# A change to a kernel

A Trainium2 kernel in raw Bass. Each change is traced through the code before it is run; then its result is given, and at the end why.

## The inputs

From the reference program:

~~~python
kernel_name = 'mk_adaln_attn_ffn_d1_seqx_r8_0d362e'
~~~

The reference program's inputs, by name, type and shape:

~~~text
x: float32 [32, 128, 128]
cond_64: float32 [32, 64]
fside_16xSxS_0: float32 [16, 128, 128]
mask_BxS_bk0: bool [32, 128]
L0_cond_wt: float32 [8, 128]
L0_cond_wg: float32 [8, 64]
L0_cond_w_gate: float32 [8, 128, 64]
L0_cond_w_up: float32 [8, 128, 64]
L0_cond_w_down: float32 [8, 64, 128]
L0_cond_sw_gate: float32 [128, 128]
L0_cond_sw_up: float32 [128, 128]
L0_cond_sw_down: float32 [128, 128]
L0_attn_ln_g: float32 [128]
L0_attn_ln_b: float32 [128]
L0_attn_in_proj_w: float32 [512, 128]
L0_attn_conv_w: float32 [256, 1, 4]
L0_attn_conv_b: float32 [256]
L0_attn_x_proj_w: float32 [40, 256]
L0_attn_dt_proj_w: float32 [256, 8]
L0_attn_dt_proj_b: float32 [256]
L0_attn_A_log: float32 [256, 16]
L0_attn_D: float32 [256]
L0_attn_out_proj_w: float32 [128, 256]
L0_cond2_g_in: float32 [128]
L0_cond2_null_attn_bias: float32 [16]
L0_cond2_Wq: float32 [128, 1024]
L0_cond2_Wkv: float32 [128, 128]
L0_cond2_Wo: float32 [1024, 128]
L0_cond2_g_out: float32 [128]
L0_ffn_router_W: float32 [128, 15]
L0_ffn_router_b: float32 [15]
L0_ffn_sW1: float32 [128, 128]
L0_ffn_sb1: float32 [128]
L0_ffn_sW2: float32 [128, 128]
L0_ffn_sb2: float32 [128]
L0_ffn_eW1: float32 [15, 128, 128]
L0_ffn_eb1: float32 [15, 128]
L0_ffn_eW2: float32 [15, 128, 128]
L0_ffn_eb2: float32 [15, 128]
~~~

## The kernel

This version passes the check below. Parts that the changes do not touch are left out, as marked.

~~~python
from contextlib import ExitStack
import concourse.bass as bass
from concourse import mybir
ALU = mybir.AluOpType
ACT = mybir.ActivationFunctionType
AX = mybir.AxisListType
F32 = mybir.dt.float32
BF16 = mybir.dt.bfloat16
U8 = mybir.dt.uint8
P = 128
GB = 4
T = GB * P
EPS = 1e-5
NEG = -1.0e30
TAPS = 4
NS = 16
NH, DH = 16, 64
EA, KA = 8, 2
ED, KD = 15, 3
DTR = 8
LEAK = 0.01
CLAMP = 30.0
WORK = 5
SENT = -1.0
# ... lines 25 to 27 left out
class Steps:
    def __init__(self, sem, names):
        self.sem, self.names, self.no, self.next = sem, names, {n: i for i, n in enumerate(names)}, 0
        assert len(self.no) == len(names)
    def done(self, name):
        assert self.names[self.next] == name, (self.names[self.next], name)
        self.next = (self.next + 1) % len(self.names)
        return self.sem, 1
    def at(self, name, g=0):
        return self.sem, g * len(self.names) + self.no[name] + 1
class WorkBanks:
    def __init__(self, uses, before=()):
# ... lines 40 to 42 left out
        self.bank = {u: (i - n) % WORK for i, u in enumerate(uses)}
# ... lines 44 to 48 left out
SHIFT = {"mix": 3, "pre": 2, "scan": 2, "att": 1, "ffn": 0}
STAGES = ("mix", "pre", "scan", "att", "ffn")
ORDER = """
# ... lines 52 to 70 left out
SCHEDULE = [tuple(item.split(".")) for item in ORDER.split()]
PV_HEADS = [(0, 6), (6, 11), (11, 16)]
# ... lines 73 to 79 stand in the diff
    "mix": {"xT": ["xT"], "lgA": ["lgA"], "cwA": ["cwA"], **{f"m{k}": [f"gate{k}", f"up{k}", f"wide{k}"] for k in range(4)},
# ... lines 81 to 83 left out
    "att": {"op": ["op"], "xn2T": ["xn2T"], **{f"q{k}": [f"q{k}"] for k in range(8)}, "k": ["k"], "v": ["v"],
            **{f"S{b}": [f"s{i}_{b}" for i in range(4)] for b in range(GB)},
            **{f"T{b}": [f"t{i}_{b}" for i in range(4)] for b in range(GB)},
            **{f"V{b}": [f"pv{i}_{b}" for i in range(3)] for b in range(GB)},
# ... lines 88 to 94 stand in the diff
    "mix": {"xT": ["xT"], "router": ["exp"], "cwA": ["cw3"], **{f"m{k}": [f"gate{k}"] for k in range(5)}, "moe": ["y"],
# ... lines 96 to 99 left out
    "att": {"norm": NORM_A, "xn2T": ["xnT"], **{f"q{k}": [f"q{k}"] for k in range(8)}, "k": ["k"], "v": ["v", "null"],
            **{f"P{b}": [f"p_{b}", f"pn_{b}"] for b in range(GB)},
            **{f"T{b}": [f"t{i}_{b}" for i in range(4)] for b in range(GB)},
# ... lines 103 to 113 stand in the diff
             **{f"d{s}": [f"drive{s + 1}"] for s in range(NS - 1)}, **{f"r{s}": [f"read{s}"] for s in range(NS)}},
# ... lines 115 to 117 left out
    "ffn": {"norm": NORM_V, "lgD": ["lg"], "router": router_steps(KD), **{f"e{e}": [f"c{e}"] for e in range(ED)}, "fin": ["out"]},
}
POOL_STEPS = {
    "pre": {"xy": ["xy"]},
# ... lines 122 to 128 stand in the diff
    return [step for st, item in SCHEDULE if st == stage for step in table[stage].get(item, [])]
# ... lines 130 to 132 left out
def mixture_block_kernel(nc, A, out):
    x, cond_64, fside, mask = A["x"], A["cond_64"], A["fside_16xSxS_0"], A["mask_BxS_bk0"]
    NB = x.shape[0]
    NG = NB // GB
    assert x.shape[1] == P and x.shape[2] == P and NB % GB == 0
    with ExitStack() as ctx:
        def sb(name, shape, dt=F32):
            return ctx.enter_context(nc.sbuf_tensor(name, shape, dt))
        def sem(name):
            return ctx.enter_context(nc.semaphore(name))
        work = [ctx.enter_context(nc.psum_tensor(f"work{i}", [P, 512], F32)) for i in range(WORK)]
        b_wide = ctx.enter_context(nc.psum_tensor("b_wide", [P, 512], F32))
        c_wide = ctx.enter_context(nc.psum_tensor("c_wide", [P, 512], F32))
        ffn_sum = ctx.enter_context(nc.psum_tensor("ffn_sum", [P, 512], F32))
        ident = sb("ident", [P, P])
        ident_bf = sb("ident_bf", [P, P], BF16)
        ones_row = sb("ones_row", [1, P])
        first_row = sb("first_row", [P, P], BF16)
# ... lines 151 to 166 stand in the diff
        cond_logits = sb("cond_logits", [P, NB, EA])
# ... lines 168 to 184 left out
        o_row = sb("o_row", [1, P])
# ... lines 186 to 204 stand in the diff
        mx = {st: sb(f"mx_{st}", [P, GB]) for st in both}
        zs = {st: sb(f"zs_{st}", [P, GB]) for st in both}
        ds_ = sb("ds_", [P, GB])
        pr = {"mix": sb("pr_mix", [P, GB, 16]), "ffn": sb("pr_ffn", [P, GB, 24])}
# ... lines 209 to 217 stand in the diff
        xy = sb("xy", [P, GB, P])
        xn_t = sb("xn_t", [P, GB, TAPS - 1 + P])
# ... lines 220 to 229 left out
        x2_n = sb("x2_n", [P, GB, P])
        x2_kept = sb("x2_kept", [P, GB, P])
# ... lines 232 to 234 left out
        v_a = sb("v_a", [P, GB, DH + 1])
        s_null = sb("s_null", [P, GB, NH])
        key_mask = sb("key_mask", [P, T], BF16)
        sc = sb("sc", [P, 2, NH, P])
# ... lines 239 to 244 left out
        a_n = sb("a_n", [P, GB, P])
        xf_t = sb("xf_t", [P, T])
# ... lines 247 to 253 stand in the diff
        null_prod = sc[:, 1, 8:16, :].rearrange("p a n -> p (a n)").rearrange("p (h d) -> p h d", h=NH)
# ... lines 255 to 259 left out
        loaded = [sem(f"loaded{i}") for i in range(3)]
        consts = sem("consts")
# ... lines 262 to 272 stand in the diff
            for name, table in (("pe", PE_STEPS), ("act", ACT_STEPS), ("dve", DVE_STEPS), ("pool", POOL_STEPS)))
        pe_mix, pe_pre, pe_scan, pe_att, pe_ffn = (pe_s[st] for st in STAGES)
        act_mix, act_pre, act_scan, act_att, act_ffn = (act_s[st] for st in STAGES)
        dve_mix, dve_pre, dve_scan, dve_att, dve_ffn = (dve_s[st] for st in STAGES)
# ... lines 277 to 285 stand in the diff
            **{u: (act_pre, u) for u in ("u0", "u1", "r0", "r1")},
            "bc": (dve_pre, "bc_r"), "d0": (dve_pre, "de0"), "d1": (dve_pre, "de1"),
            "op": (dve_att, "x2"), "xn2T": (act_att, "xnT"), **{f"q{k}": (act_att, f"q{k}") for k in range(8)},
            "k": (act_att, "k"), "v": (act_att, "null"),
# ... lines 290 to 297 stand in the diff
            return tuple(st for st in STAGES if 0 <= i + SHIFT[st] < NG)
        LOOP = (1, NG - 3)
        assert all(stages_of(i) == STAGES for i in range(*LOOP))
        banks_of = {}
        before = ()
# ... lines 303 to 317 left out
        def row(ap):
            return ap.rearrange("(a n) -> a n", a=1)
        ip = A["L0_attn_in_proj_w"]
        xp = A["L0_attn_x_proj_w"]
        wkv = A["L0_cond2_Wkv"]
# ... lines 323 to 331 stand in the diff
                (sw_up[:], A["L0_cond_sw_up"]),
# ... lines 333 to 351 left out
            -1: [
# ... lines 353 to 358 left out
                (null_v[0:DH, :], cond_64[1, :].rearrange("(p a) -> p a", a=1)),
# ... lines 360 to 372 stand in the diff
            h0 = head_at(4 * quad)
            loads[-1].append((bias[:, 4 * quad:4 * quad + 4, :], fside[h0:h0 + 7:2, :, :].rearrange("h i j -> i h j")))
            loads[-1].append((vn_row[:, DH + 4 * quad:DH + 4 * quad + 4],
                              row(A["L0_cond2_null_attn_bias"])[:, h0:h0 + 7:2]))
# ... lines 377 to 385 stand in the diff
            def setup(part):
                with nc.allow_non_contiguous_dma(reason="vectors of a value a partition, once"):
                    for p in {-3: [-3], -2: [-2, -1], -1: []}[part]:
# ... lines 389 to 411 stand in the diff
        def _(pool):
            pool.memset(ident[:], 0.0).then_inc(consts, 1)
# ... lines 414 to 419 left out
            pool.wait_ge(consts, 4)
# ... lines 421 to 427 stand in the diff
            pool.affine_select(out=bias[:], in_=bias[:], compare_op=ALU.is_ge, fill=NEG, base=0,
# ... lines 429 to 439 left out
                        pool.tensor_tensor(xy[:], x_n[:], y_n[:], ALU.add).then_inc(*pool_pre.done("xy"))
# ... lines 441 to 468 left out
        def _(act):
# ... lines 470 to 485 left out
            def setup(part):
# ... lines 487 to 494 left out
                for use, step, dst, (rows, columns) in copies[part]:
                    act.wait_ge(*pe_set.at(use))
# ... lines 497 to 514 stand in the diff
                    act.activation(x_t[:], out_of("xT")[:], copy).then_inc(*act_mix.done("xT"))
                elif item == "router":
                    act.wait_ge(*dve_mix.at("ls", g))
# ... lines 518 to 531 stand in the diff
                        act.wait_ge(*pool_pre.at("xy", g - 1))
# ... lines 533 to 631 left out
            def ffn(item, g, out_of):
# ... lines 633 to 639 left out
                elif item == "xfT":
                    act.wait_ge(*pe_ffn.at("xfT", g))
                    act.activation(xf_t[:], out_of("xfT")[:], copy, scale=g_out).then_inc(*act_ffn.done("xfT"))
                elif item == "router":
# ... lines 644 to 662 stand in the diff
            todo = {"mix": mix, "pre": pre, "scan": scan, "att": att, "ffn": ffn}
# ... lines 664 to 669 left out
        def _(dve):
            def setup(part):
                dve.wait_ge(*all_loaded(part))
# ... lines 673 to 679 stand in the diff
                    dve.tensor_tensor(idn[0:3 * n, 32:32 + n], idn[0:3 * n, 0:n], ident[0:3 * n, 2 * n:3 * n],
# ... lines 681 to 687 stand in the diff
                dve.wait_ge(*act_set.at("cond"))
# ... lines 689 to 695 left out
            def setup_last():
# ... lines 697 to 702 left out
                for quad in range(4):
                    h0 = head_at(4 * quad)
# ... lines 705 to 715 stand in the diff
                dve.wait_ge(*mine.at(f"st{GB - 1}", g))
                dve.memset(gap[:, gaps:gaps + 1], 0.0)
                for b in range(GB):
# ... lines 719 to 730 stand in the diff
                dve.wait_ge(*mine.at("mx", g))
# ... lines 732 to 744 left out
                dve.tensor_tensor(cw_[:, :, 0:E], pr_[:, :, 0:E], rest_[:, :, 0:E], ALU.subtract).then_inc(*mine.done("sel"))
# ... lines 746 to 753 left out
                dve.reciprocal(zs_[:], zs_[:]).then_inc(*mine.done("ri"))
# ... lines 755 to 768 stand in the diff
                    dve.wait_ge(*pe_mix.at("lgA", g))
                    dve.tensor_tensor(lg["mix"][:, :, 0:EA], out_of("lgA")[:, 0:GB * EA].rearrange("p (b e) -> p b e", b=GB),
                                      cond_logits[:, bass.ds(g * GB, GB), :], ALU.add).then_inc(*dve_mix.done("lg"))
                elif item == "router":
                    router("mix", g, EA, KA, 3)
# ... lines 774 to 783 stand in the diff
                                      ALU.mult).then_inc(*dve_mix.done(f"gu{k}" if k < 4 else "h4"))
                    if k < 4:
                        dve.wait_ge(*dve_mix.at(f"gu{k}", g))
                        dve.wait_ge(*pe_mix.at(f"wide{k}", g))
                        dve.tensor_tensor(hid[:, k, :], gate_s[:, k % 2, :], out_of(f"wide{k}")[:],
# ... lines 789 to 795 stand in the diff
                    dve.tensor_tensor(bc_r, out_of("bc")[0:64, :], bc3[0:64, :],
# ... lines 797 to 845 left out
            def att(item, g, out_of):
# ... lines 847 to 854 left out
                elif item == "op":
# ... lines 856 to 859 left out
                    dve.tensor_tensor(x2_n[:], out_of("op")[:].rearrange("p (b d) -> p b d", b=GB), xy[:],
# ... lines 861 to 867 stand in the diff
                                      ALU.mult).then_inc(*dve_att.done("mask"))
# ... lines 869 to 883 left out
                elif item[0] == "V":
# ... lines 885 to 889 left out
                    dve.reciprocal(den[:], den[:]).then_inc(*dve_att.done(f"rden_{b}"))
# ... lines 891 to 910 stand in the diff
                    dve.tensor_tensor(x2_kept[:], out_of("fin")[:].rearrange("p (b d) -> p b d", b=GB), x2_kept[:],
                                      ALU.add).then_inc(*dve_ffn.done("out"))
# ... lines 913 to 919 left out
        def _(pe):
# ... lines 921 to 926 left out
            def transposes(part, use, items):
                o = set_claim(part, use)
                for dst, src, n in items(o):
                    ins = pe.transpose(dst, src, ident[0:n, 0:n])
                ins.then_inc(*pe_set.done(use))
            def set_claim(part, use):
                return take(part, banks_of[part], "set", use)
            def setup(part):
# ... lines 935 to 942 stand in the diff
                              stop=True).then_inc(*pe_set.done("s_cond"))
# ... lines 944 to 955 left out
                else:
                    transposes(part, "s_out", lambda o: [(o[:, h * P:(h + 1) * P], out_n[:, h, :], P) for h in range(2)])
                    o = set_claim(part, "s_crow")
# ... lines 959 to 966 stand in the diff
                for b in range(GB):
                    ins = pe.transpose(seq(o, b), src[:, b, :], ident[:])
                return ins
            def parts_to_rows(o, parts):
                for b in range(GB):
                    ins = pe.transpose(o[:].bitcast(BF16)[:, b * P:(b + 1) * P], parts[:, b, :], ident_bf[:])
                return ins
            def product(o, lhsT, rhs):
                return pe.matmul(o[:], lhsT, rhs, start=True, stop=True)
            def mix(item, g, claim):
# ... lines 977 to 979 left out
                elif item == "lgA":
# ... lines 981 to 984 left out
                    ins.then_inc(*pe_mix.done("lgA"))
# ... lines 986 to 992 stand in the diff
                    product(claim(f"gate{k}"), w_gate[:, pair, :].rearrange("p e m -> p (e m)"),
                            x_t[:]).then_inc(*pe_mix.done(f"gate{k}"))
                    product(claim(f"up{k}"), w_up[:, pair, :].rearrange("p e m -> p (e m)"),
                            x_t[:]).then_inc(*pe_mix.done(f"up{k}"))
# ... lines 997 to 1003 stand in the diff
                elif item == "moe":
# ... lines 1005 to 1010 left out
                    ins.then_inc(*pe_mix.done("moe"))
# ... lines 1012 to 1018 stand in the diff
# ... lines 1019 to 1057 left out
            def att(item, g, claim):
                if item == "op":
# ... lines 1060 to 1065 left out
                    ins.then_inc(*pe_att.done("op"))
# ... lines 1067 to 1073 stand in the diff
                    pe.wait_ge(*act_att.at("xnT", g))
# ... lines 1075 to 1138 left out
            def ffn(item, g, claim):
                def accumulate(e):
                    pe.wait_ge(*dve_ffn.at(f"c{e}", g))
                    pe.matmul(ffn_sum[:], f_w2[:, e, :], fh[:, e % 3, :], start=False,
                              stop=(e == ED - 1)).then_inc(*pe_ffn.done(f"acc{e}"))
# ... lines 1144 to 1176 stand in the diff
# ... lines 1177 to 1205 left out
~~~

## The check

Each version is built for the chip and then run in the instruction-level simulator with its race detector on. The run must end, and the outputs must be finite and agree with the reference within bounds. A version can fail by a data race, a semaphore race, a deadlock, NaN or inf, wrong values, a read of memory that it has not written, or a refusal by the build. The simulator fills memory that was never written with NaN and refuses most reads of bytes that still belong to an earlier tile.

## Change 1, to the kernel above

~~~diff
--- before.py
+++ after.py
@@ -73,7 +73,8 @@
 FFN_EXPERTS = [f"e{e}" for e in range(ED)]
 def router_steps(k):
     return (["mx", "ls"] + [f"top{b}" for b in range(GB)] + ["cut"] + [f"rest{b}" for b in range(GB)]
-            + ["sel", "z"] + (["d", "ds"] if k == KA else []) + ["ri", "cw", "hi", "r", "mid", "lo"])
+            + ["sel", "z"] + (["d", "ds"] if k == KA else []) + ["ri", "cw"]
+            + (["hi", "r", "mid", "lo"] if k == KA else []))
 NORM_V = [f"{w}{b}" for w in ("st", "mv", "xn") for b in range(GB)]
 NORM_A = ["lnv", "rstd"]
 PE_STEPS = {
@@ -88,7 +89,7 @@
             **{f"O{b}": [f"o{i}_{b}" for i in range(2)] for b in range(GB)},
             **{f"W{b}": [f"wo_{b}"] for b in range(GB)}},
     "ffn": {"xfT": ["xfT"], "lgD": ["lgD"], "cwD": ["cwD"], "z15": ["z15"], "acc-1": ["acc-1"],
-            **{f"e{e}": [f"z{e}", f"cw{e}"] + ([f"acc{e - 1}"] if e else []) for e in range(ED)},
+            **{f"e{e}": [f"z{e}"] + ([f"acc{e - 1}"] if e else []) for e in range(ED)},
             "acc14": ["acc14"], "fin": ["fin"]},
 }
 ACT_STEPS = {
@@ -103,11 +104,11 @@
             **{f"V{b}": [f"{v}{i}_{b}" for i in range(3) for v in ("pv", "sum")] for b in range(GB)},
             **{f"O{b}": [f"o{i}_{b}" for i in range(2)] for b in range(GB)},
             **{f"W{b}": [f"wo_{b}"] for b in range(GB)}},
-    "ffn": {"keep": ["keep"], "norm": NORM_A, "xfT": ["xfT"], "router": ["exp"], "cwD": ["cw3"], "z15": ["h15"],
-            **{f"e{e}": [f"h{e}"] for e in range(ED)}, "fin": ["ff"]},
+    "ffn": {"keep": ["keep"], "norm": NORM_A, "xfT": ["xfT"], "router": ["exp"], "cwD": ["cw"], "z15": ["h15"],
+            "fin": ["ff"]},
 }
 DVE_STEPS = {
-    "mix": {"lgA": ["lg"], "router": router_steps(KA), **{f"m{k}": [f"lk{k}", f"gu{k}", f"h{k}"] for k in range(4)}, "m4": ["lk4", "h4"],
+    "mix": {"lgA": ["lg"], "router": router_steps(KA), **{f"m{k}": [f"gu{k}", f"h{k}"] for k in range(4)}, "m4": ["h4"],
             "norm": NORM_V},
     "pre": {"bc": ["bc_r", "bc_lo"], "d": ["cl0", "cl1"], "sp": ["de0", "de1", "du"]},
     "scan": {"start": ["drive0"], **{f"h{s}": [f"state{s}"] for s in range(NS)},
@@ -122,7 +123,7 @@
     "scan": {f"r{s}": [f"y{s}"] for s in range(1, NS)},
     "att": {**{f"S{b}": [f"null_{b}", f"sub_{b}"] for b in range(GB)}, **{f"V{b}": [f"on_{b}"] for b in range(GB)}},
 }
-SETUP_USES = {-3: ["s_small", "s_cond"], -2: ["s_conv0", "s_conv1", "s_res", "s_xp", "s_dt"], -1: ["s_out", "s_crow"]}
+SETUP_USES = {-3: ["s_small", "s_cond"], -2: ["s_conv0", "s_conv1", "s_res", "s_xp", "s_dt"], -1: ["s_out", "s_crow", "s_eb", "s_ebt"]}
 def first(g):
     return isinstance(g, int) and g == 0
 def in_order(table, stage):
@@ -151,16 +152,12 @@
         eps_col = sb("eps_col", [P, 1])
         sel_bc = sb("sel_bc", [96, 32], BF16)
         sel_a = sb("sel_a", [3 * EA, EA, 64], BF16)
-        sel_d = sb("sel_d", [P, ED], BF16)
         w_gate = sb("w_gate", [P, EA, 64])
         w_up = sb("w_up", [P, EA, 64])
         w_down = sb("w_down", [P, 4, P])
         sw_gate = sb("sw_gate", [P, P])
         sw_up = sb("sw_up", [P, P])
         sw_down = sb("sw_down", [P, P])
-        wt_n = sb("wt_n", [EA, P])
-        wg_n = sb("wg_n", [EA, 64])
-        cond_n = sb("cond_n", [NB, 64])
         wt_t = sb("wt_t", [P, EA])
         wg_t = sb("wg_t", [64, EA])
         cond_t = sb("cond_t", [64, NB])
@@ -186,19 +183,20 @@
         bias = sb("bias", [P, NH, P])
         mask_u8 = sb("mask_u8", [P, T], U8)
         r_w = sb("r_w", [P, ED])
-        r_b = sb("r_b", [1, ED])
+        r_b = sb("r_b", [P, ED])
         f_w1 = sb("f_w1", [P, ED, P])
         f_w2 = sb("f_w2", [P, ED, P])
         fs_w1 = sb("fs_w1", [P, P])
         fs_w2 = sb("fs_w2", [P, P])
         f_b1 = sb("f_b1", [P, ED])
-        eb2_p = sb("eb2_p", [3 * ED, 3, P], BF16)
+        f_nb1 = sb("f_nb1", [P, ED])
+        eb2_s = sb("eb2_s", [ED, P])
         x_n = sb("x_n", [P, GB, P])
         x_t = sb("x_t", [P, T])
         stats = {st: sb(f"stats_{st}", [P, GB, 6]) for st in ("mix", "att", "ffn")}
         mv = {st: sb(f"mv_{st}", [P, GB, 2]) for st in ("mix", "att", "ffn")}
         rstd = {st: sb(f"rstd_{st}", [P, GB]) for st in ("mix", "att", "ffn")}
-        xn_n = {st: sb(f"xn_n_{st}", [P, GB, P]) for st in ("mix", "att", "ffn")}
+        xn_n = sb("xn_n", [P, GB, P])
         gap = sb("gap", [P, 7])
         both = ("mix", "ffn")
         lg = {st: sb(f"lg_{st}", [P, GB, 16]) for st in both}
@@ -209,9 +207,11 @@
         top8 = {st: sb(f"top8_{st}", [P, GB, 8]) for st in both}
         rest = {st: sb(f"rest_{st}", [P, GB, 24]) for st in both}
         cw = {st: sb(f"cw_{st}", [P, GB, 16]) for st in both}
-        cwr = {st: sb(f"cwr_{st}", [P, GB, 16]) for st in both}
-        cw3 = {st: sb(f"cw3_{st}", [P, GB, P], BF16) for st in both}
-        cw3_t = {"mix": sb("cw3_t_mix", [3 * EA, T], BF16), "ffn": sb("cw3_t_ffn", [3 * ED, T], BF16)}
+        cwr = sb("cwr", [P, GB, 16])
+        cw3 = sb("cw3", [P, GB, P], BF16)
+        cw3_t = sb("cw3_t", [3 * EA, T], BF16)
+        cw_t = sb("cw_t", [ED, T])
+        cw_wide = sb("cw_wide", [P, 3, T])
         gate_s = sb("gate_s", [P, 2, T])
         hid = sb("hid", [P, 5, T])
         y_n = sb("y_n", [P, GB, P])
@@ -247,7 +247,8 @@
         fh = sb("fh", [P, 4, T])
         ff_t = fh[:, 0, :]
         idn = sc[:, 1, 0, :]
-        eb2_r, eb_rest = sc[0:3 * ED, 1, 1, :], sc[0:3 * ED, 1, 2, :]
+        eb2_r, eb_col = sc[0:ED, 1, 1, :], sc[:, 1, 2, 64:64 + ED]
+        wt_n, wg_n, cond_n = sc[0:EA, 1, 7, :], sc[0:EA, 1, 3, 64:128], sc[0:NB, 1, 2, 0:64]
         null_k = sc[:, 1, 3, 0:DH]
         cond_prod = sc[0:64, 1, 4:6, :].rearrange("p a n -> p (a n)")[:, 0:NB * EA].rearrange("p (b e) -> p b e", b=NB)
         ones_64 = sc[0:64, 1, 6, :]
@@ -262,11 +263,12 @@
         x_loaded = sem("x_loaded")
         mask_loaded = sem("mask_loaded")
         stored = sem("stored")
+        cw_rows = [sem(f"cw_rows{i}") for i in range(3)]
         act_set = Steps(sem("act_set"), ["ident_bf", "wt", "wg", "cond", "logits", "a_exp", "a_neg", "conv0", "conv1",
-                                         "res", "xp", "dt", "out", "crow", "eb_hi", "eb_mid"])
-        dve_set = Steps(sem("dve_set"), ["idn0", "idn1", "sel_bc", "ida0", "ida1", "sel_a", "idd0", "idd1", "sel_d", "prod"]
+                                         "res", "xp", "dt", "out", "crow", "eb"])
+        dve_set = Steps(sem("dve_set"), ["idn0", "idn1", "sel_bc", "ida0", "ida1", "sel_a", "prod"]
                         + [f"conv{i}" for i in range(8)] + ["null_p", "null_s"] + [f"wn{i}" for i in range(4)]
-                        + ["neg_v", "eb_r", "eb_lo"])
+                        + ["neg_v", "neg_b1", "eb"])
         pe_set = Steps(sem("pe_set"), [use for part in SETUP_USES.values() for use in part])
         pe_s, act_s, dve_s, pool_s = (
             {st: Steps(sem(f"{name}_{st}"), in_order(table, st)) for st in STAGES if st in table}
@@ -277,9 +279,9 @@
         pool_pre, pool_scan, pool_att = (pool_s[st] for st in ("pre", "scan", "att"))
         released = {
             **{f"s_{n}": (act_set, n) for n in ("conv0", "conv1", "res", "out", "xp", "dt", "crow")},
-            "s_small": (act_set, "cond"), "s_cond": (act_set, "logits"),
+            "s_small": (act_set, "cond"), "s_cond": (act_set, "logits"), "s_eb": (act_set, "eb"), "s_ebt": (dve_set, "eb"),
             "xT": (act_mix, "xT"), "lgA": (dve_mix, "lg"), "cwA": (act_mix, "cw3"),
-            **{f"gate{k}": (dve_mix, f"lk{k}") for k in range(5)},
+            **{f"gate{k}": (act_mix, f"gate{k}") for k in range(5)},
             **{f"up{k}": (dve_mix, f"gu{k}") for k in range(4)}, "up4": (dve_mix, "h4"),
             **{f"wide{k}": (dve_mix, f"h{k}") for k in range(4)},
             "moe": (act_mix, "y"), "xnT": (act_mix, "xnT"),
@@ -290,8 +292,8 @@
             **{f"{w}_{b}": (dve_att, f"{w}_{b}") for b in range(GB) for w in ("s0", "s1", "s2", "s3")},
             **{f"{w}_{b}": (act_att, f"{w}_{b}") for b in range(GB) for w in ("t0", "t1", "t2", "t3", "o0", "o1", "wo")},
             **{f"pv{i}_{b}": (act_att, f"sum{i}_{b}") for b in range(GB) for i in range(3)},
-            "xfT": (act_ffn, "xfT"), "lgD": (dve_ffn, "lg"), "cwD": (act_ffn, "cw3"), "z15": (act_ffn, "h15"),
-            **{f"z{e}": (act_ffn, f"h{e}") for e in range(ED)}, **{f"cw{e}": (dve_ffn, f"c{e}") for e in range(ED)},
+            "xfT": (act_ffn, "xfT"), "lgD": (dve_ffn, "lg"), "cwD": (act_ffn, "cw"), "z15": (act_ffn, "h15"),
+            **{f"z{e}": (dve_ffn, f"c{e}") for e in range(ED)},
             "fin": (dve_ffn, "out"),
         }
         def stages_of(i):
@@ -323,9 +325,9 @@
         wo = A["L0_cond2_Wo"]
         loads = {
             -3: [
-                (wt_n[:], A["L0_cond_wt"]),
-                (wg_n[:], A["L0_cond_wg"]),
-                (cond_n[:], cond_64),
+                (wt_n, A["L0_cond_wt"]),
+                (wg_n, A["L0_cond_wg"]),
+                (cond_n, cond_64),
                 (w_gate[:], A["L0_cond_w_gate"].rearrange("e h m -> h e m")),
                 (w_up[:], A["L0_cond_w_up"].rearrange("e h m -> h e m")),
                 (sw_gate[:], A["L0_cond_sw_gate"]),
@@ -360,13 +362,13 @@
                 (null_v[DH:P, :], cond_64[1, :].rearrange("(p a) -> p a", a=1)),
                 (vn_row[:, 0:DH], cond_64[1:2, :]),
                 (r_w[:], A["L0_ffn_router_W"]),
-                (r_b[:], row(A["L0_ffn_router_b"])),
+                (r_b[:], row(A["L0_ffn_router_b"]).to_broadcast([P, ED])),
                 (f_w1[:], A["L0_ffn_eW1"].rearrange("e d h -> d e h")),
                 (f_w2[:], A["L0_ffn_eW2"].rearrange("e h d -> h e d")),
                 (fs_w1[:], A["L0_ffn_sW1"]),
                 (fs_w2[:], A["L0_ffn_sW2"]),
                 (f_b1[:], A["L0_ffn_eb1"].rearrange("e h -> h e")),
-                *[(eb2_r[ED * i:ED * i + ED, :], A["L0_ffn_eb2"]) for i in range(3)],
+                (eb2_r, A["L0_ffn_eb2"]),
             ],
         }
         for quad in range(4):
@@ -377,9 +379,11 @@
         for pos in range(NH):
             h = head_at(pos)
             loads[-1].append((w_o[DH * (pos % 2):DH * (pos % 2) + DH, pos // 2, :], wo[h * DH:(h + 1) * DH, :]))
+        def row_loaded(e, g):
+            return cw_rows[e % 3], 16 * (ED // 3 * g + e // 3 + 1)
         def all_loaded(part):
             return loaded[part + 3], 16 * len(loads[part])
-        CONSTS = 16
+        CONSTS = 15
         BIAS = CONSTS + 1
         @block.sync
         def _(sp):
@@ -389,23 +393,32 @@
                         for dst, src in loads[p]:
                             sp.dma_start(dst, src).then_inc(loaded[p + 3], 16)
             def body(i, banks, stages):
-                if "att" in stages:
-                    g = i + SHIFT["att"]
-                    if not first(g):
-                        sp.wait_ge(*dve_att.at("mask", g - 1))
-                    sp.dma_start(mask_u8[:], mask[bass.ds(g * GB, GB), :].rearrange("(o b) s -> o (b s)", o=1)
-                                 .to_broadcast([P, T])).then_inc(mask_loaded, 16)
-                if "mix" in stages:
-                    g = i + SHIFT["mix"]
-                    if not first(g):
-                        sp.wait_ge(*pool_pre.at("xy", g - 1))
-                    sp.dma_start(x_n[:], x[bass.ds(g * GB, GB), :, :].rearrange("b s d -> s b d")
-                                 ).then_inc(x_loaded, 16)
-                if "ffn" in stages:
-                    g = i + SHIFT["ffn"]
-                    sp.wait_ge(*dve_ffn.at("out", g))
-                    sp.dma_start(out[bass.ds(g * GB, GB), :, :].rearrange("b s d -> s b d"), x2_kept[:]
-                                 ).then_inc(stored, 16)
+                for stage, item in SCHEDULE:
+                    if stage not in stages:
+                        continue
+                    g = i + SHIFT[stage]
+                    if (stage, item) == ("att", "end"):
+                        if not first(g):
+                            sp.wait_ge(*dve_att.at("mask", g - 1))
+                        sp.dma_start(mask_u8[:], mask[bass.ds(g * GB, GB), :].rearrange("(o b) s -> o (b s)", o=1)
+                                     .to_broadcast([P, T])).then_inc(mask_loaded, 16)
+                    elif (stage, item) == ("mix", "xT"):
+                        if not first(g):
+                            sp.wait_ge(*pool_pre.at("xy", g - 1))
+                        sp.dma_start(x_n[:], x[bass.ds(g * GB, GB), :, :].rearrange("b s d -> s b d")
+                                     ).then_inc(x_loaded, 16)
+                    elif stage == "ffn" and item in FFN_EXPERTS:
+                        e = int(item[1:])
+                        if e == 0:
+                            sp.wait_ge(*act_ffn.at("cw", g))
+                        if e >= 3:
+                            sp.wait_ge(*dve_ffn.at(f"c{e - 3}", g))
+                        sp.dma_start(cw_wide[:, e % 3, :], cw_t[e:e + 1, :].unsqueeze(1).to_broadcast([1, P, T])
+                                     ).then_inc(cw_rows[e % 3], 16)
+                    elif (stage, item) == ("ffn", "fin"):
+                        sp.wait_ge(*dve_ffn.at("out", g))
+                        sp.dma_start(out[bass.ds(g * GB, GB), :, :].rearrange("b s d -> s b d"), x2_kept[:]
+                                     ).then_inc(stored, 16)
             run_bodies(sp, setup, body)
             sp.wait_ge(stored, 16 * NG)
         @block.gpsimd
@@ -421,7 +434,7 @@
             pool.memset(first_row[64:65, :], 1.0).then_inc(consts, 1)
             pool.wait_ge(consts, 5)
             for t, v in ((ones_row[:], 1.0), (ones_64, 1.0), (eps_col[:], EPS), (pr["mix"][:], SENT),
-                         (pr["ffn"][:], SENT), (xn_t[:], 0.0), (cw3["mix"][:], 0.0), (cw3["ffn"][:], 0.0), (v_a[:], 1.0),
+                         (pr["ffn"][:], SENT), (xn_t[:], 0.0), (cw3[:], 0.0), (v_a[:], 1.0),
                          (decay[:], 0.0), (dtw_n[:, :, 0:96], 0.0)):
                 pool.memset(t, v).then_inc(consts, 1)
             pool.wait_ge(*all_loaded(-1))
@@ -497,18 +510,15 @@
                     act.activation(dst, work[banks_of[part].bank[("set", use)]][rows, columns],
                                    copy).then_inc(*act_set.done(step))
                 if part == -1:
-                    act.activation(eb2_p[:, 0, :], eb2_r, copy).then_inc(*act_set.done("eb_hi"))
-                    act.wait_ge(*dve_set.at("eb_r"))
-                    act.activation(eb2_p[:, 1, :], eb_rest, copy).then_inc(*act_set.done("eb_mid"))
+                    act.wait_ge(*pe_set.at("s_eb"))
+                    act.activation(eb_col, work[banks_of[part].bank[("set", "s_eb")]][:, 0:ED],
+                                   copy).then_inc(*act_set.done("eb"))
             def normalise(stage, g):
                 dve, mine = dve_s[stage], act_s[stage]
                 act.wait_ge(*dve.at(f"mv{GB - 1}", g))
                 act.activation(rstd[stage][:], mv[stage][:, :, 1], ACT.Ln, bias=eps_col[:]).then_inc(*mine.done("lnv"))
                 act.wait_ge(*mine.at("lnv", g))
                 act.activation(rstd[stage][:], rstd[stage][:], ACT.Exp, scale=-0.5).then_inc(*mine.done("rstd"))
-            def weights_t(stage, use, n, src, g):
-                act.wait_ge(*pe_s[stage].at(use, g))
-                act.activation(cw3_t[stage][:], src[:].bitcast(BF16)[0:n, 0:T], copy).then_inc(*act_s[stage].done("cw3"))
             def mix(item, g, out_of):
                 if item == "xT":
                     act.wait_ge(*pe_mix.at("xT", g))
@@ -518,14 +528,16 @@
                     act.activation(pr["mix"][:, :, 0:EA], lg["mix"][:, :, 0:EA], ACT.Exp,
                                    scale=0.5).then_inc(*act_mix.done("exp"))
                 elif item == "cwA":
-                    weights_t("mix", "cwA", 3 * EA, out_of("cwA"), g)
+                    act.wait_ge(*pe_mix.at("cwA", g))
+                    act.activation(cw3_t[:], out_of("cwA")[:].bitcast(BF16)[0:3 * EA, 0:T],
+                                   copy).then_inc(*act_mix.done("cw3"))
                 elif item in ("m0", "m1", "m2", "m3", "m4"):
                     k = int(item[1:])
                     act.wait_ge(*pe_mix.at(f"gate{k}", g))
                     if k >= 2:
                         act.wait_ge(*dve_mix.at(f"h{k - 2}", g))
-                    act.activation(gate_s[:, k % 2, :], out_of(f"gate{k}")[:],
-                                   copy).then_inc(*act_mix.done(f"gate{k}"))
+                    act.activation(gate_s[:, k % 2, :], out_of(f"gate{k}")[:], ACT.Prelu,
+                                   alpha=LEAK).then_inc(*act_mix.done(f"gate{k}"))
                 elif item == "moe":
                     act.wait_ge(*pe_mix.at("moe", g))
                     if not first(g):
@@ -644,19 +656,14 @@
                     act.wait_ge(*dve_ffn.at("ls", g))
                     act.activation(pr["ffn"][:, :, 0:ED], lg["ffn"][:, :, 0:ED], ACT.Exp).then_inc(*act_ffn.done("exp"))
                 elif item == "cwD":
-                    weights_t("ffn", "cwD", 3 * ED, out_of("cwD"), g)
+                    act.wait_ge(*pe_ffn.at("cwD", g))
+                    if not first(g):
+                        for e in range(ED - 3, ED):
+                            act.wait_ge(*row_loaded(e, g - 1))
+                    act.activation(cw_t[:], out_of("cwD")[0:ED, :], copy).then_inc(*act_ffn.done("cw"))
                 elif item == "z15":
                     act.wait_ge(*pe_ffn.at("z15", g))
                     act.activation(fh[:, 3, :], out_of("z15")[:], ACT.Relu, bias=sb1).then_inc(*act_ffn.done("h15"))
-                elif item in FFN_EXPERTS:
-                    e = int(item[1:])
-                    act.wait_ge(*pe_ffn.at(f"z{e}", g))
-                    if e >= 3:
-                        act.wait_ge(*pe_ffn.at(f"acc{e - 3}", g))
-                    elif e == 0 and not first(g):
-                        act.wait_ge(*pe_ffn.at("fin", g - 1))
-                    act.activation(fh[:, e % 3, :], out_of(f"z{e}")[:], ACT.Relu,
-                                   bias=f_b1[:, e:e + 1]).then_inc(*act_ffn.done(f"h{e}"))
                 elif item == "fin":
                     act.wait_ge(*pe_ffn.at("acc14", g))
                     act.activation(ff_t, ffn_sum[:], ACT.Identity, bias=sb2).then_inc(*act_ffn.done("ff"))
@@ -673,7 +680,7 @@
                 {-3: setup_mix, -2: setup_scan, -1: setup_last}[part]()
             def setup_mix():
                 dve.wait_ge(consts, CONSTS)
-                for tag, n, sel, width in (("n", 32, sel_bc[:], 0), ("a", EA, sel_a[:], 64), ("d", ED, sel_d[0:3 * ED, :], 0)):
+                for tag, n, sel, width in (("n", 32, sel_bc[:], 0), ("a", EA, sel_a[:], 64)):
                     dve.tensor_tensor(idn[0:3 * n, 0:n], ident[0:3 * n, 0:n], ident[0:3 * n, n:2 * n],
                                       ALU.add).then_inc(*dve_set.done(f"id{tag}0"))
                     dve.wait_ge(*dve_set.at(f"id{tag}0"))
@@ -681,7 +688,7 @@
                                       ALU.add).then_inc(*dve_set.done(f"id{tag}1"))
                     dve.wait_ge(*dve_set.at(f"id{tag}1"))
                     src = idn[0:3 * n, 32:32 + n]
-                    name = {"n": "sel_bc", "a": "sel_a", "d": "sel_d"}[tag]
+                    name = {"n": "sel_bc", "a": "sel_a"}[tag]
                     dve.tensor_copy(sel, src.unsqueeze(2).to_broadcast([3 * n, n, width]) if width else src
                                     ).then_inc(*dve_set.done(name))
                     dve.wait_ge(*dve_set.at(name))
@@ -705,11 +712,11 @@
                     dve.tensor_scalar(w_vn[:, DH + 4 * quad:DH + 4 * quad + 4], null_sum[:, h0:h0 + 7:2], DH ** -0.5, None,
                                       ALU.mult).then_inc(*dve_set.done(f"wn{quad}"))
                 dve.tensor_scalar(vn_row[:, 0:DH], vn_row[:, 0:DH], -1.0, None, ALU.mult).then_inc(*dve_set.done("neg_v"))
-                dve.wait_ge(*act_set.at("eb_hi"))
-                dve.tensor_tensor(eb_rest, eb2_r, eb2_p[:, 0, :], ALU.subtract).then_inc(*dve_set.done("eb_r"))
-                dve.wait_ge(*act_set.at("eb_mid"))
-                dve.tensor_tensor(eb2_p[:, 2, :], eb_rest, eb2_p[:, 1, :], ALU.subtract).then_inc(*dve_set.done("eb_lo"))
-            def normalise(stage, src, g, gaps):
+                dve.tensor_scalar(f_nb1[:], f_b1[:], -1.0, None, ALU.mult).then_inc(*dve_set.done("neg_b1"))
+                dve.wait_ge(*pe_set.at("s_ebt"))
+                dve.tensor_tensor(eb2_s[:], work[banks_of[-1].bank[("set", "s_ebt")]][0:ED, 0:P], eb2_r,
+                                  ALU.add).then_inc(*dve_set.done("eb"))
+            def normalise(stage, src, dst, g, gaps):
                 mine, others = dve_s[stage], act_s[stage]
                 for b in range(GB):
                     dve.bn_stats(stats[stage][:, b, :], src[:, b, :]).then_inc(*mine.done(f"st{b}"))
@@ -719,12 +726,11 @@
                     dve.bn_aggr(mv[stage][:, b, :], stats[stage][:, b, :]).then_inc(*mine.done(f"mv{b}"))
                 dve.wait_ge(*others.at("rstd", g))
                 for b in range(GB):
-                    dve.tensor_scalar(xn_n[stage][:, b, :], src[:, b, :], mv[stage][:, b, 0:1], rstd[stage][:, b:b + 1],
+                    dve.tensor_scalar(dst[:, b, :], src[:, b, :], mv[stage][:, b, 0:1], rstd[stage][:, b:b + 1],
                                       ALU.subtract, ALU.mult).then_inc(*mine.done(f"xn{b}"))
             def router(stage, g, E, K, gaps):
                 mine, others = dve_s[stage], act_s[stage]
-                lg_, mx_, pr_, top_, rest_, zs_, cw_, cwr_, cw3_ = (
-                    t[stage] for t in (lg, mx, pr, top8, rest, zs, cw, cwr, cw3))
+                lg_, mx_, pr_, top_, rest_, zs_, cw_ = (t[stage] for t in (lg, mx, pr, top8, rest, zs, cw))
                 w = pr_.shape[2]
                 dve.wait_ge(*mine.at("lg", g))
                 dve.tensor_reduce(mx_[:], lg_[:, :, 0:E], AX.X, ALU.max).then_inc(*mine.done("mx"))
@@ -755,14 +761,16 @@
                 dve.wait_ge(*mine.at("ri", g))
                 dve.tensor_tensor(cw_[:, :, 0:E], cw_[:, :, 0:E], zs_[:].unsqueeze(2).to_broadcast([P, GB, E]),
                                   ALU.mult).then_inc(*mine.done("cw"))
+                if stage == "ffn":
+                    return
                 dve.wait_ge(*mine.at("cw", g))
-                dve.tensor_copy(cw3_[:, :, 0:E], cw_[:, :, 0:E]).then_inc(*mine.done("hi"))
+                dve.tensor_copy(cw3[:, :, 0:E], cw_[:, :, 0:E]).then_inc(*mine.done("hi"))
                 dve.wait_ge(*mine.at("hi", g))
-                dve.tensor_tensor(cwr_[:, :, 0:E], cw_[:, :, 0:E], cw3_[:, :, 0:E], ALU.subtract).then_inc(*mine.done("r"))
+                dve.tensor_tensor(cwr[:, :, 0:E], cw_[:, :, 0:E], cw3[:, :, 0:E], ALU.subtract).then_inc(*mine.done("r"))
                 dve.wait_ge(*mine.at("r", g))
-                dve.tensor_copy(cw3_[:, :, E:2 * E], cwr_[:, :, 0:E]).then_inc(*mine.done("mid"))
+                dve.tensor_copy(cw3[:, :, E:2 * E], cwr[:, :, 0:E]).then_inc(*mine.done("mid"))
                 dve.wait_ge(*mine.at("mid", g))
-                dve.tensor_tensor(cw3_[:, :, 2 * E:3 * E], cwr_[:, :, 0:E], cw3_[:, :, E:2 * E],
+                dve.tensor_tensor(cw3[:, :, 2 * E:3 * E], cwr[:, :, 0:E], cw3[:, :, E:2 * E],
                                   ALU.subtract).then_inc(*mine.done("lo"))
             def mix(item, g, out_of):
                 if item == "lgA":
@@ -774,10 +782,6 @@
                 elif item in ("m0", "m1", "m2", "m3", "m4"):
                     k = int(item[1:])
                     dve.wait_ge(*act_mix.at(f"gate{k}", g))
-                    dve.scalar_tensor_tensor(out=gate_s[:, k % 2, :], in0=out_of(f"gate{k}")[:], scalar=LEAK,
-                                             in1=gate_s[:, k % 2, :], op0=ALU.mult,
-                                             op1=ALU.max).then_inc(*dve_mix.done(f"lk{k}"))
-                    dve.wait_ge(*dve_mix.at(f"lk{k}", g))
                     dve.wait_ge(*pe_mix.at(f"up{k}", g))
                     dst = gate_s[:, k % 2, :] if k < 4 else hid[:, 4, :]
                     dve.tensor_tensor(dst, gate_s[:, k % 2, :], out_of(f"up{k}")[:],
@@ -789,7 +793,9 @@
                                           ALU.mult).then_inc(*dve_mix.done(f"h{k}"))
                 elif item == "norm":
                     dve.wait_ge(*act_mix.at("y", g))
-                    normalise("mix", y_n, g, 0)
+                    if not first(g) and g != 1:
+                        dve.wait_ge(*pe_att.at("xn2T", g - 2))
+                    normalise("mix", y_n, xn_n, g, 0)
             def pre(item, g, out_of):
                 if item == "bc":
                     dve.wait_ge(*act_pre.at("dt", g))
@@ -861,7 +867,8 @@
                                       ALU.add).then_inc(*dve_att.done("x2"))
                 elif item == "norm":
                     dve.wait_ge(*dve_att.at("x2", g))
-                    normalise("att", x2_n, g, 1)
+                    dve.wait_ge(*pe_mix.at("xnT", g + 1))
+                    normalise("att", x2_n, xn_n, g, 1)
                 elif item == "v":
                     dve.wait_ge(mask_loaded, 16 * (g + 1))
                     dve.tensor_scalar(key_mask[:], mask_u8[:], -1.0, -NEG, ALU.add,
@@ -891,20 +898,24 @@
             def ffn(item, g, out_of):
                 if item == "norm":
                     dve.wait_ge(*act_att.at(f"wo_{GB - 1}", g))
-                    normalise("ffn", a_n, g, 2)
+                    normalise("ffn", a_n, a_n, g, 2)
                 elif item == "lgD":
                     dve.wait_ge(*pe_ffn.at("lgD", g))
-                    dve.tensor_copy(lg["ffn"][:, :, 0:ED],
-                                    out_of("lgD")[:, 0:GB * ED].rearrange("p (b e) -> p b e", b=GB)
-                                    ).then_inc(*dve_ffn.done("lg"))
+                    dve.tensor_tensor(lg["ffn"][:, :, 0:ED], out_of("lgD")[:, 0:GB * ED].rearrange("p (b e) -> p b e", b=GB),
+                                      r_b[:].unsqueeze(1).to_broadcast([P, GB, ED]), ALU.add).then_inc(*dve_ffn.done("lg"))
                 elif item == "router":
                     router("ffn", g, ED, KD, 5)
                 elif item in FFN_EXPERTS:
                     e = int(item[1:])
-                    dve.wait_ge(*act_ffn.at(f"h{e}", g))
-                    dve.wait_ge(*pe_ffn.at(f"cw{e}", g))
-                    dve.tensor_tensor(fh[:, e % 3, :], fh[:, e % 3, :], out_of(f"cw{e}")[:],
-                                      ALU.mult).then_inc(*dve_ffn.done(f"c{e}"))
+                    dve.wait_ge(*pe_ffn.at(f"z{e}", g))
+                    dve.wait_ge(*row_loaded(e, g))
+                    if e >= 3:
+                        dve.wait_ge(*pe_ffn.at(f"acc{e - 3}", g))
+                    elif e == 0 and not first(g):
+                        dve.wait_ge(*pe_ffn.at("fin", g - 1))
+                    dve.scalar_tensor_tensor(out=fh[:, e % 3, :], in0=out_of(f"z{e}")[:], scalar=f_nb1[:, e:e + 1],
+                                             in1=cw_wide[:, e % 3, :], op0=ALU.max,
+                                             op1=ALU.mult).then_inc(*dve_ffn.done(f"c{e}"))
                 elif item == "fin":
                     dve.wait_ge(*pe_ffn.at("fin", g))
                     dve.wait_ge(*act_ffn.at("keep", g))
@@ -935,8 +946,8 @@
                 pe.wait_ge(*all_loaded(part))
                 if part == -3:
                     pe.wait_ge(consts, CONSTS)
-                    transposes(part, "s_small", lambda o: ((o[:, 0:EA], wt_n[:], EA), (o[0:64, 128:128 + EA], wg_n[:], EA),
-                                                           (o[0:64, 256:256 + NB], cond_n[:], NB)))
+                    transposes(part, "s_small", lambda o: ((o[:, 0:EA], wt_n, EA), (o[0:64, 128:128 + EA], wg_n, EA),
+                                                           (o[0:64, 256:256 + NB], cond_n, NB)))
                     o = set_claim(part, "s_cond")
                     pe.wait_ge(*dve_set.at("prod"))
                     pe.matmul(o[:, 0:NB * EA], ones_64, cond_prod.rearrange("p b e -> p (b e)"), start=True,
@@ -959,8 +970,14 @@
                     for k in range(8):
                         ins = pe.matmul(o[0:1, 0:P], null_v[:], w_o[:, k, :], start=(k == 0), stop=(k == 7))
                     ins.then_inc(*pe_set.done("s_crow"))
-                    pe.wait_ge(*act_set.at("eb_mid"))
-                    pe.wait_ge(*dve_set.at("eb_lo"))
+                    o = set_claim(part, "s_eb")
+                    for e in range(ED):
+                        ins = pe.matmul(o[:, e:e + 1], f_w2[:, e, :], f_b1[:, e:e + 1], start=True, stop=True)
+                    ins.then_inc(*pe_set.done("s_eb"))
+                    pe.wait_ge(*act_set.at("eb"))
+                    o = set_claim(part, "s_ebt")
+                    pe.transpose(o[0:ED, 0:P], eb_col, ident[:]).then_inc(*pe_set.done("s_ebt"))
+                    pe.wait_ge(*dve_set.at("eb"))
             def seq(t, b):
                 return t[:, b * P:(b + 1) * P]
             def to_features(o, src):
@@ -986,7 +1003,7 @@
                 elif item == "cwA":
                     o = claim("cwA")
                     pe.wait_ge(*dve_mix.at("lo", g))
-                    parts_to_rows(o, cw3["mix"]).then_inc(*pe_mix.done("cwA"))
+                    parts_to_rows(o, cw3).then_inc(*pe_mix.done("cwA"))
                 elif item in ("m0", "m1", "m2", "m3"):
                     k = int(item[1:])
                     pair = slice(2 * k, 2 * k + 2)
@@ -997,7 +1014,7 @@
                     o = claim(f"wide{k}")
                     pe.wait_ge(*act_mix.at("cw3", g))
                     product(o, sel_a[:, pair, :].rearrange("p e m -> p (e m)"),
-                            cw3_t["mix"][:]).then_inc(*pe_mix.done(f"wide{k}"))
+                            cw3_t[:]).then_inc(*pe_mix.done(f"wide{k}"))
                 elif item == "m4":
                     product(claim("gate4"), sw_gate[:], x_t[:]).then_inc(*pe_mix.done("gate4"))
                     product(claim("up4"), sw_up[:], x_t[:]).then_inc(*pe_mix.done("up4"))
@@ -1012,7 +1029,7 @@
                 elif item == "xnT":
                     o = claim("xnT")
                     pe.wait_ge(*dve_mix.at(f"xn{GB - 1}", g))
-                    to_features(o, xn_n["mix"]).then_inc(*pe_mix.done("xnT"))
+                    to_features(o, xn_n).then_inc(*pe_mix.done("xnT"))
             def pre(item, g, claim):
                 if item in ("u0", "u1"):
                     h = int(item[1:])
@@ -1067,7 +1084,7 @@
                 elif item == "xn2T":
                     o = claim("xn2T")
                     pe.wait_ge(*dve_att.at(f"xn{GB - 1}", g))
-                    to_features(o, xn_n["att"]).then_inc(*pe_att.done("xn2T"))
+                    to_features(o, xn_n).then_inc(*pe_att.done("xn2T"))
                 elif item[0] == "q":
                     o = claim(item)
                     k = int(item[1:])
@@ -1144,33 +1161,31 @@
                 if item == "xfT":
                     o = claim("xfT")
                     pe.wait_ge(*dve_ffn.at(f"xn{GB - 1}", g))
-                    to_features(o, xn_n["ffn"]).then_inc(*pe_ffn.done("xfT"))
+                    to_features(o, a_n).then_inc(*pe_ffn.done("xfT"))
                 elif item == "lgD":
                     o = claim("lgD")
                     pe.wait_ge(*act_ffn.at("xfT", g))
                     for b in range(GB):
-                        pe.matmul(o[:, b * ED:(b + 1) * ED], seq(xf_t, b), r_w[:], start=True, stop=False)
-                        ins = pe.matmul(o[:, b * ED:(b + 1) * ED], ones_row[:], r_b[:], start=False, stop=True)
+                        ins = pe.matmul(o[:, b * ED:(b + 1) * ED], seq(xf_t, b), r_w[:], start=True, stop=True)
                     ins.then_inc(*pe_ffn.done("lgD"))
                 elif item == "cwD":
                     o = claim("cwD")
-                    pe.wait_ge(*dve_ffn.at("lo", g))
-                    parts_to_rows(o, cw3["ffn"]).then_inc(*pe_ffn.done("cwD"))
+                    pe.wait_ge(*dve_ffn.at("cw", g))
+                    for b in range(GB):
+                        ins = pe.transpose(o[0:ED, b * P:(b + 1) * P], cw["ffn"][:, b, 0:ED], ident[:])
+                    ins.then_inc(*pe_ffn.done("cwD"))
                 elif item == "z15":
                     product(claim("z15"), fs_w1[:], xf_t[:]).then_inc(*pe_ffn.done("z15"))
                 elif item == "acc-1":
                     if not first(g):
                         pe.wait_ge(*act_ffn.at("ff", g - 1))
-                    pe.wait_ge(*act_ffn.at("cw3", g))
-                    for part in range(3):
-                        pe.matmul(ffn_sum[:], eb2_p[:, part, :], cw3_t["ffn"][:], start=(part == 0), stop=False)
+                    pe.wait_ge(*act_ffn.at("cw", g))
+                    pe.matmul(ffn_sum[:], eb2_s[:], cw_t[:], start=True, stop=False)
                     pe.wait_ge(*act_ffn.at("h15", g))
                     pe.matmul(ffn_sum[:], fs_w2[:], fh[:, 3, :], start=False, stop=False).then_inc(*pe_ffn.done("acc-1"))
                 elif item in FFN_EXPERTS:
                     e = int(item[1:])
                     product(claim(f"z{e}"), f_w1[:, e, :], xf_t[:]).then_inc(*pe_ffn.done(f"z{e}"))
-                    product(claim(f"cw{e}"), sel_d[0:3 * ED, e:e + 1].to_broadcast([3 * ED, P]),
-                            cw3_t["ffn"][:]).then_inc(*pe_ffn.done(f"cw{e}"))
                     if e:
                         accumulate(e - 1)
                 elif item == "acc14":
~~~

### Trace

1. The diff, in order:
   - `router_steps` drops hi/r/mid/lo for ffn. PE ffn drops `cw{e}`, ACT ffn drops `h{e}`, and DVE mix drops `lk{k}`.
   - Setup gains PSUM uses `s_eb` and `s_ebt`.
   - Buffers: `sel_d` and `eb2_p` go. `wt_n`, `wg_n`, `cond_n` and `eb_col` become views of `sc`. `r_b` becomes [P, ED]. `f_nb1`, `eb2_s`, `cw_t` and `cw_wide` are new.
   - `xn_n` becomes one buffer for mix and att; ffn normalises `a_n` in place.
   - Semaphores `cw_rows0..2` are added, and `CONSTS` goes to 15.
   - `gate{k}` and `z{e}` get new releasers.
   - SP walks SCHEDULE and issues row broadcasts.
   - ACT uses Prelu. DVE does max-times-weight. PE transposes fp32 weights.
   - New waits guard `xn_n` in both norms.

2. Constants. The pool list loses one memset, `cw3["ffn"]`, and `CONSTS` drops 16 to 15, which agrees. `BIAS` follows it as 16.

3. Setup views of `sc[:, 1]`: `idn` has slot 0, `eb2_r` slot 1, `cond_n` slot 2 columns 0:64, and `eb_col` slot 2 columns 64:79. `null_k` has slot 3 columns 0:64 and `wg_n` columns 64:128. `cond_prod` has slots 4-5, `ones_64` slot 6, `wt_n` slot 7, and `null_prod` slots 8-15. They are disjoint.

4. Folded bias. PE writes column e as `f_w2[:, e, :]`.T @ `f_b1[:, e]`, 15 columns in one bank. Does each `start=True` damage earlier columns? The Trainium skill's PSUM page says that it clears bits and not data, and nothing accumulates here. ACT copies to `eb_col` after `pe_set` s_eb. PE transposes after `act_set` eb. DVE adds `eb2_r` after s_ebt, and PE waits for `dve_set` eb. The chain has no cycle. Part -1 has four uses for five banks.

5. Expert algebra: relu(z+b)·c = max(z, −b)·c + b·c. The second part sums to c·(W2ᵀb), which `eb2_s` holds. `f_nb1` is −`f_b1`. The values agree. The DVE operands are one PSUM tensor, one SBUF tensor and a pointer scalar, so only one tensor comes from PSUM.

6. Row broadcasts. Slot e%3 takes five loads a group. For e=0, g=0 the wait is 16, for e=14, g=0 it is 16·5=80, and for e=0, g=1 it is 16·6=96. For e≥3, SP waits for `c{e-3}`, which itself followed the row wait, so two loads of one slot are never in flight together. Can group g rewrite `cw_t` while a row still reads it? ACT waits on `row_loaded` for e=12, 13, 14 of g-1, and those follow the earlier ones slot by slot. PE's read in `acc-1` is followed by `acc14` and `ff` on ACT before the next group. Closed.

7. Prelu. `gate{k}` PSUM is now read by ACT alone, and the releaser is ACT's `gate{k}`, which agrees. DVE waits for that same step before multiplying. Slot reuse still waits for `h{k-2}`.

8. Shared `xn_n`. Mix runs group i+3 and att group i+1 in body i. Mix norm has `if not first(g) and g != 1: dve.wait_ge(*pe_att.at("xn2T", g - 2))`, and g-2 = i+1, the att group of the same body. Att norm has `dve.wait_ge(*pe_mix.at("xnT", g + 1))`, and g+1 = i+2, the mix group of the previous body. The intended order in a body is att norm, then mix norm. The ORDER lines that decide it are left out.

9. Run the att wait by hand.
   - First: i=-1, g=0 waits for mix group 1, produced in body -2. Satisfied.
   - Middle: g=5 waits for mix group 6, produced in body 3, before body 4. Satisfied.
   - Late: g=NG-2 in body NG-3 waits for mix group NG-1, produced in body NG-4. Satisfied.
   - Last: g=NG-1 in body NG-2 waits for mix group NG.

   Does a mix group NG exist? `stages_of` admits a stage only where `0 <= i + SHIFT[st] < NG`, so mix ends at group NG-1.

10. Put values to it. Let L be the number of names in `pe_mix`, and n the index of xnT. `at("xnT", NG)` returns `g * len(self.names) + self.no[name] + 1` = NG·L + n + 1. `done` returns an increment of 1 for each step, L in a group over NG groups, so the semaphore ends at NG·L. The wait needs at least NG·L + 1. Is there a guard? The added line stands bare between the x2 wait and `normalise("att", ...)`, unlike the mix side, which tests its edge groups. Nothing else printed increments that semaphore. The printed `at` has no clamp.

11. Consequence: DVE stops at att norm of the last group. `xn` steps never come, so PE waits at `pe.wait_ge(*dve_att.at(f"xn{GB - 1}", g))`, and SP waits for `out` of the last group and then for `stored` at 16·NG. All of them block for ever. The count does not depend on timing or on ORDER.

12. Remaining places.
    - `a_n` in place: PE xfT now reads `a_n`, while ACT later writes the next group's. The W lines with their guard are left out.
    - SP's `x_n` load moves to the xT item with the same xy guard; its position relative to the rows depends on hidden ORDER.
    - Space: +8764 bytes of new buffers a partition (`cw_wide` 6144, `cw_t` 2048, `eb2_s` 512, `f_nb1` 60) against about 8.2 KiB removed. The growth is small.

13. Weighing. The unreachable wait of step 10 is certain on every schedule. A race on `a_n` or a refusal of the growth in SBUF would be met sooner, but no printed line supports either. The forecast is that the run processes all groups but the last through att norm and then hangs on DVE.

Verdict before the run: it deadlocks (chance of passing: 3 in 100).

### Result

The version was refused by the build.

~~~text
ValueError: Cannot take boolean of RuntimeValue at compile time! Try & or | instead
  line 929, in _: run_bodies(dve, setup, body)
  line 316, in run_bodies: body(i, banks_of[LOOP[0]], STAGES)
  line 928, in body: todo[stage](item, i + SHIFT[stage], lambda use: work[banks.bank[(stage, use)]])
  line 796, in mix: if not first(g) and g != 1:
~~~

## Trying a fix

The build stops in `mix` at `if not first(g) and g != 1:`, a line the change added. The frame `body(i, banks_of[LOOP[0]], STAGES)` passes a runtime `i`, so `g` is a RuntimeValue. `first(g)` tests `isinstance(g, int)` and gives False, so `and` goes on to `g != 1`, which has no truth value at build time. The repair must skip groups 0 and 1 only where `g` is a plain integer; loop groups start at 1+3=4, so they always need the wait. Step 10 found a second fault this message hides: att group NG-1 waits for at least NG·L+n+1 where the count ends at NG·L. That wait needs the same integer test, because mix group NG never exists; group NG-2 already waited for mix group NG-1.

~~~diff
--- before.py
+++ after.py
@@ -794,5 +794,5 @@
                 elif item == "norm":
                     dve.wait_ge(*act_mix.at("y", g))
-                    if not first(g) and g != 1:
+                    if not (isinstance(g, int) and g < 2):
                         dve.wait_ge(*pe_att.at("xn2T", g - 2))
                     normalise("mix", y_n, xn_n, g, 0)
@@ -868,5 +868,6 @@
                 elif item == "norm":
                     dve.wait_ge(*dve_att.at("x2", g))
-                    dve.wait_ge(*pe_mix.at("xnT", g + 1))
+                    if not (isinstance(g, int) and g == NG - 1):
+                        dve.wait_ge(*pe_mix.at("xnT", g + 1))
                     normalise("att", x2_n, xn_n, g, 1)
                 elif item == "v":
~~~

Both conditions are now decided in Python: runtime groups keep both waits, and the edge groups drop only waits without a partner. As to mix's last read of `xn_n`, the last att norm stays safe, since DVE already waited for mix group NG-1's `xnT`. Remaining risks rest on left-out lines: the place of att norm before mix norm in ORDER, the place of `("att", "end")` among the row waits on SP, and the guard of `a_n`. PE code is also not yet built. Passing is somewhat likelier than not. Chance of passing: 62 in 100.

The patched version stopped with an error in the simulator.

~~~text
NotImplementedError: the simulator doesn't model ACTIVATE function Prelu
~~~

### A second try, on top of the first

The first try built, so the RuntimeValue fault is gone; its hidden partner, the att wait of step 10, has not been reached. The message now names `ACT.Prelu`, which change 1 put in mix items m0 to m4 in place of `copy`. The check cannot run that function, so no gate value can be produced. Step 7 checked only the semaphores of that edit. The repair can supply max(x, 0.01·x) from operations already in the passing kernel. A product with `up{k}` would need a third operand, so one DVE step cannot hold both. The earlier form is restored: ACT copies the gate, DVE's `lk{k}` takes LEAK·gate max copy. As DVE reads `gate{k}` in PSUM again, its bank must be released by `lk{k}`, and DVE_STEPS must count that step.

~~~diff
--- before.py
+++ after.py
@@ -109,5 +109,5 @@
 }
 DVE_STEPS = {
-    "mix": {"lgA": ["lg"], "router": router_steps(KA), **{f"m{k}": [f"gu{k}", f"h{k}"] for k in range(4)}, "m4": ["h4"],
+    "mix": {"lgA": ["lg"], "router": router_steps(KA), **{f"m{k}": [f"lk{k}", f"gu{k}", f"h{k}"] for k in range(4)}, "m4": ["lk4", "h4"],
             "norm": NORM_V},
     "pre": {"bc": ["bc_r", "bc_lo"], "d": ["cl0", "cl1"], "sp": ["de0", "de1", "du"]},
@@ -282,5 +282,5 @@
             "s_small": (act_set, "cond"), "s_cond": (act_set, "logits"), "s_eb": (act_set, "eb"), "s_ebt": (dve_set, "eb"),
             "xT": (act_mix, "xT"), "lgA": (dve_mix, "lg"), "cwA": (act_mix, "cw3"),
-            **{f"gate{k}": (act_mix, f"gate{k}") for k in range(5)},
+            **{f"gate{k}": (dve_mix, f"lk{k}") for k in range(5)},
             **{f"up{k}": (dve_mix, f"gu{k}") for k in range(4)}, "up4": (dve_mix, "h4"),
             **{f"wide{k}": (dve_mix, f"h{k}") for k in range(4)},
@@ -537,6 +537,6 @@
                     if k >= 2:
                         act.wait_ge(*dve_mix.at(f"h{k - 2}", g))
-                    act.activation(gate_s[:, k % 2, :], out_of(f"gate{k}")[:], ACT.Prelu,
-                                   alpha=LEAK).then_inc(*act_mix.done(f"gate{k}"))
+                    act.activation(gate_s[:, k % 2, :], out_of(f"gate{k}")[:],
+                                   copy).then_inc(*act_mix.done(f"gate{k}"))
                 elif item == "moe":
                     act.wait_ge(*pe_mix.at("moe", g))
@@ -783,4 +783,8 @@
                     k = int(item[1:])
                     dve.wait_ge(*act_mix.at(f"gate{k}", g))
+                    dve.scalar_tensor_tensor(out=gate_s[:, k % 2, :], in0=out_of(f"gate{k}")[:], scalar=LEAK,
+                                             in1=gate_s[:, k % 2, :], op0=ALU.mult,
+                                             op1=ALU.max).then_inc(*dve_mix.done(f"lk{k}"))
+                    dve.wait_ge(*dve_mix.at(f"lk{k}", g))
                     dve.wait_ge(*pe_mix.at(f"up{k}", g))
                     dst = gate_s[:, k % 2, :] if k < 4 else hid[:, 4, :]
~~~

The four places return to the form that passed before the change, and they agree on step names, bank release and waits; no new buffer is needed. The rest of change 1 stays. The run should go past the mix gates into code not yet simulated: the row broadcasts, shared `xn_n`, in-place `a_n` and SP's order of loads. A deadlock or race there depends on left-out ORDER lines and remains the main risk. Chance of passing: 66 in 100.

The patched version passed the check.

The pass confirms that the version with both sets of edits builds and completes, a result not checked on a chip. The patch cures the build fault and keeps both `xn_n` waits where they have a partner. It gives up one part of the change, Prelu on ACT, and brings back the separate DVE step `lk{k}`. That second set of edits only meets what the simulator can run; no fault of the kernel was shown there. The second try also called the bare att wait of step 10 not yet reached, but the first try had already put it under a guard. The att guard was tested by no run alone, so the hang it prevents rests on the count. No other place to mend shows in the printed lines.

## Why change 1 failed

The deciding rule is that an `if` in Python may ask only for the truth of values known while the kernel is built. The rule comes from the message, and `first` shows how the code respects it: its `isinstance` test comes before its comparison. Before the change, the mix norm waited only for `act_mix.at("y", g)` before `normalise` and needed no edge test, because mix and att each had their own `xn_n` buffer.

The second rule is that a kernel can pass this check only with functions that the simulator models, and Prelu is not one of them. Before the change, ACT copied the gate and DVE took the maximum with its LEAK multiple. That message is a limit of the simulator. It neither faults the arithmetic of the change nor tells what a chip would do.

The att wait for a group past the end is a further fault, shown by the count alone. No run was made with that wait left bare.

On a chip. The build refuses this version, so no program exists and nothing reaches a chip.

The trace in hindsight. Step 8 quoted `if not first(g) and g != 1: dve.wait_ge(*pe_att.at("xn2T", g - 2))` and treated `g` as a number in every body. Step 10 even set this side up as the one that "tests its edge groups". Neither asked what type `g` has inside the loop. The printed code answers: `first` begins with `isinstance(g, int)`, a test needed only if `g` is sometimes no int, `LOOP = (1, NG - 3)` marks a range of bodies, and DRAM slices use `bass.ds(g * GB, GB)`. Comparing `g` bare in an `if` breaks that convention.

The arithmetic of steps 9 and 10 stands, and the patched version guards that wait, but step 13 ranked a run-time hang first when the build refuses earlier. Step 11 also named the wrong wait and group for SP: in ffn group NG-2 SP comes to `sp.wait_ge(*act_ffn.at("cw", g))` before the wait for `out`, and `cw` would never come either, so SP could not get past it.

Step 7 followed the semaphores of the Prelu edit and did not ask whether the check can run a function that no other printed line uses. With the build fault gone, that stopped the first try, and the patched version does without Prelu.

Step 12 set 8764 bytes against "about 8.2 KiB removed" without adding up the removals. They come to 8222 bytes a partition, about 8.0 KiB, so the growth is 542 bytes, and no result turned on it.

To carry over. When a change adds a Python `if` on a group or loop index, check whether the index is a runtime value in the looped body and whether an `isinstance(g, int)` test short-circuits before every comparison. Place a build refusal ahead of any run-time hang found in the same change, and ask of each newly used function whether the check can run it.
